# A change to a kernel

A Trainium2 kernel in Tile. Each change is traced through the code before it is run; then its result is given, and at the end why.

## The kernel

This version passes the check below. Parts that the changes do not touch are left out, as marked.

~~~python
import math
from contextlib import ExitStack
import concourse.bass as bass
import concourse.tile as tile
from concourse import mybir
from concourse._compat import with_exitstack
F32 = mybir.dt.float32
BF = mybir.dt.bfloat16
I32 = mybir.dt.int32
AF = mybir.ActivationFunctionType
OP = mybir.AluOpType
AX = mybir.AxisListType
PSUM = bass.MemoryType.PSUM
# ... lines 14 to 16 left out
def slot_caps(n_nodes, n_edges, folded):
    nb = -(-n_nodes // 128)
# ... lines 19 to 25 left out
    for b in range(nb):
# ... lines 27 to 31 left out
def kernel_body(ctx: ExitStack, tc: tile.TileContext, x, src, dst, xe, ea, t_emb,
# ... lines 33 to 36 left out
    ve, ac, pe, po, sy = nc.vector, nc.scalar, nc.tensor, nc.gpsimd, nc.sync
    N, D = x.shape
    E = src.shape[0]
    NB = -(-N // 128)
    NP = NB * 128
    LASTP = N - (NB - 1) * 128
    LB = NB - 1
    FOLD = NP - N if NB >= 12 else 0
    ORDER = [1, LB] + list(range(2, 8)) + [0] + list(range(8, LB)) if FOLD else list(range(NB))
    KB = slot_caps(N, E, FOLD)
    KMAX = max(KB)
    KTOP = KB[0] + 1 if FOLD else round(E / N + 2.8 * math.sqrt(E / N))
    KEYS = max(KTOP - KB[LB] + 1, 4)
    assert KMAX <= 64 and E > 128
    T = -(-E // 128)
    OHT = 26 if T % 26 == 0 else max(k for k in range(1, 27) if T % k == 0)
    EP = E + 128
    KP = -(-N // 256)
    NC = 2 * KP
    NN = 256 * KP
    FAR = NN
    GMAX = -(-KMAX // 4)
    SUMK = sum(KB)
    KOFF = [sum(KB[:b]) for b in range(NB)]
    ctx.enter_context(tc.manual_schedule())
    const = ctx.enter_context(tc.tile_pool(name="const", bufs=1))
# ... lines 63 to 65 left out
    def gather(o, table, idx, bound=None):
        r = po.indirect_dma_start(out=o, out_offset=None, in_=table,
# ... lines 68 to 71 left out
    def scatter(table, idx, i, bound=None, group=None):
        if group and group[-1] is last_dma[0]:
            po.memset(pad1, 0.0)
        r = po.indirect_dma_start(out=table, out_offset=bass.IndirectOffsetOnAxis(ap=idx, axis=0),
# ... lines 76 to 86 left out
    def bc(ap, n, d):
        return ap[:, :, None].to_broadcast([128, n, d])
# ... lines 89 to 92 left out
    cnt_d = dram("cnt", [NN, 1], I32)
    rk_d = dram("rk", [NN, 1], I32)
    xn_d = dram("xn", [NN, 130])
    b1_d = dram("b1t", [NN, 132])
# ... lines 97 to 99 left out
    eat_s = dram("eats", [NP, GMAX * 128], BF)
# ... lines 101 to 106 left out
    ov1_d = dram("ov1", [NP, 128])
# ... lines 108 to 112 left out
    def prs(t):
        return t.rearrange("p (k r) -> p k r" if len(t.shape) == 2 else "p (k r) c -> p k r c", r=2)
    def blk(t, b):
        return t[b * 128:(b + 1) * 128, :]
    def cst(name, shape, dt=F32):
        return const.tile(shape, dt, name=name)
    ident = cst("ident", [128, 128])
    identb = cst("identb", [128, 128], BF)
    ones = cst("ones", [128, 128])
    epsc = cst("epsc", [128, 1])
    iota_j = cst("iota_j", [128, 64])
    iota_b = cst("iota_b", [128, NC])
    pidx = cst("pidx", [128, 1])
    ltri = cst("ltri", [128, 128])
    caps_t = cst("caps", [128, NB])
    degT = cst("degT", [128, NB])
    startT = cst("startT", [128, NB], I32)
    nT = cst("nT", [128, NB], I32)
    nX = cst("nX", [128, 1], I32)
    permF = cst("permF", [128, NB, 3])
    mdegT = cst("mdegT", [128, NB])
    rdegT = cst("rdegT", [128, NB])
    pad1 = cst("pad1", [1, 1])
    idx_all = cst("idx_all", [128, SUMK], I32)
    unsT = cst("unsT", [128, 1])
    cumE = cst("cumE", [128, NB])
    cumI = cst("cumI", [128, NB])
    capE = cst("capE", [128, NB])
    regs = const.tile([1, 4], I32, name="regs")
    setup = ExitStack()
    wrk = setup.enter_context(tc.tile_pool(name="setup", bufs=1))
    hp = setup.enter_context(tc.tile_pool(name="hist", bufs=1))
    ppt = setup.enter_context(tc.tile_pool(name="ppt", bufs=2, space=PSUM))
# ... lines 146 to 154 stand in the diff
    dstX = hp.tile([128, T + 1], I32, name="dstX")
    dstT = dstX[:, :T]
    ve.memset(dstX[R0:128, E - 127 * T if rows1 == 127 else 0:], float(FAR))
    if rows1:
        sy.dma_start(dstX[:rows1, :], dap(dst, 0, [[T, rows1], [1, T + 1]]))
    for p in range(rows1, -(-E // T)):
        sy.dma_start(dstX[p:p + 1, :min(T + 1, E - p * T)], dap(dst, p * T, [[T, 1], [1, min(T + 1, E - p * T)]]))
    def row_tile(name, n):
        return cst(name, [128, n])
    def load_row(t, ap, n):
        sy.dma_start(t, dap(ap, 0, [[0, 128], [1, n]]))
    w1 = [cst(f"w1{i}", [128, 256]) for i in range(2)]
    wea = [cst(f"wea{i}", [128, 128]) for i in range(2)]
    def load_w1(i, w):
        sy.dma_start(w1[i][:, :128], w[0:128, :])
        sy.dma_start(w1[i][:, 128:], w[128:256, :])
        sy.dma_start(wea[i], dap(w, 256 * 128, [[0, 32], [128, 4], [1, 128]]))
    b1 = [row_tile("b11", 128), row_tile("b12", 128)]
    load_w1(0, c1_w1)
    load_row(b1[0], c1_b1, 128)
    xa = npl.tile([128, NC, 128], F32, name="xa")
    KF = N // 256
    if N < NN:
        po.memset(xa[:, 2 * KF:, :], 0.0)
    for k0, k1 in ((0, KF // 2), (KF // 2, KF)):
        if k1 > k0:
            sy.dma_start(prs(xa[:, 2 * k0:2 * k1, :]), nat(x, k0, k1, 0, 128))
    left = N - 256 * KF
    for r in range(2):
        n = (left + 1 - r) // 2
        if n:
            sy.dma_start(xa[:n, 2 * KF + r, :], dap(x, (256 * KF + r) * 128, [[256, n], [1, 128]]))
    jp = wrk.tile([128, 128], I32, name="jp")
    po.iota(jp, pattern=[[1, 128]], base=0, channel_multiplier=-1)
    po.iota(pidx, pattern=[[0, 1]], base=0, channel_multiplier=1, allow_small_or_imprecise_dtypes=True)
    po.iota(iota_b, pattern=[[1, NC]], base=0, channel_multiplier=0, allow_small_or_imprecise_dtypes=True)
    iota_p = hp.tile([128, 128], F32, name="iota_p")
    po.iota(iota_p, pattern=[[1, 128]], base=0, channel_multiplier=0, allow_small_or_imprecise_dtypes=True)
    iota_pb = hp.tile([128, 128], BF, name="iota_pb")
    po.iota(iota_pb, pattern=[[2, 128]], base=0, channel_multiplier=0, allow_small_or_imprecise_dtypes=True)
    po.iota(iota_j, pattern=[[1, 64]], base=0, channel_multiplier=0, allow_small_or_imprecise_dtypes=True)
    nnat = hp.tile([128, NC], F32, name="nnat")
    po.iota(nnat, pattern=[[256, KP], [1, 2]], base=0, channel_multiplier=2, allow_small_or_imprecise_dtypes=True)
    koff = sp.tile([128, KP], F32, name="koff")
    po.iota(koff, pattern=[[-256, KP]], base=0, channel_multiplier=0, allow_small_or_imprecise_dtypes=True)
    pI = wrk.tile([128, 3], I32, name="pI")
    po.iota(pI[:, 0:1], pattern=[[0, 1]], base=0, channel_multiplier=1)
    d4 = cst("d4", [128, 4])
    po.iota(d4, pattern=[[-32, 4]], base=0, channel_multiplier=1, allow_small_or_imprecise_dtypes=True)
    zi = wrk.tile([128, 5], I32, name="zi")
    po.memset(zi, 0.0)
    sy.dma_start(rec_d[E:E + 128, :], zi)
    z0 = cst("z0", [128, 272])
    po.memset(z0, 0.0)
    po.memset(z0[:, 256:264], -BIG)
    TH = -(-T // 4)
    rparts = []
    for t0 in range(0, T, TH):
        w = min(TH, T - t0)
        sr = rp.tile([128, TH], I32, name="sr", bufs=4)
        er = rp.tile([128, TH, 4], F32, name="er", bufs=4)
        ends = [min(max(E - p * T - t0, 0), w) for p in range(128)]
        nf = sum(1 for e in ends if e == w)
        if nf < 128:
            po.memset(sr, 0.0)
            po.memset(er, 0.0)
        if nf:
            sy.dma_start(sr[:nf, :w], dap(src, t0, [[T, nf], [1, w]]))
            sy.dma_start(er[:nf, :w, :], dap(ea, t0 * 4, [[T * 4, nf], [1, w * 4]]))
        e = ends[nf] if nf < 128 else 0
        if e:
            sy.dma_start(sr[nf:nf + 1, :e], dap(src, nf * T + t0, [[T, 1], [1, e]]))
            sy.dma_start(er[nf:nf + 1, :e, :], dap(ea, (nf * T + t0) * 4, [[T * 4, 1], [1, e * 4]]))
        rparts.append((t0, w, nf, e, sr, er))
    def fill(t, z, b0, nb):
        sy.dma_start(t[b0 * 128:(b0 + nb) * 128, :].rearrange("(b p) c -> p b c", p=128),
                     z[:, None, :].to_broadcast([128, nb, t.shape[1]]))
    def rep_row(name, ap, n):
        t = row_tile(name, n)
        load_row(t, ap, n)
        return t
    cg = [rep_row("cg1", c1_g, 128), rep_row("cg2", c2_g, 128)]
    cbt = [rep_row("cbt1", c1_bt, 128), rep_row("cbt2", c2_bt, 128)]
    def rec_store(k):
        t0, w, nf, e, sr, er = rparts[k]
        rc = rp.tile([128, TH, 5], I32, name="rc")
        ac.copy(rc[:, :w, 0], sr[:, :w])
        ac.copy(rc[:, :w, 1:5].bitcast(F32), er[:, :w, :])
        if nf:
            ac.dma_start(dap(rec_d, t0 * 5, [[T * 5, nf], [1, w * 5]]), rc[:nf, :w, :])
        if e:
            ac.dma_start(dap(rec_d, (nf * T + t0) * 5, [[T * 5, 1], [1, e * 5]]), rc[nf:nf + 1, :e, :])
    ve.tensor_scalar(ident, jp, 0.0, None, op0=OP.is_equal)
    up1 = hp.tile([128, 128], F32, name="up1")
    ve.tensor_scalar(up1, jp, 1.0, None, op0=OP.is_equal)
    dif = sp.tile([128, 128], F32, name="dif")
# ... lines 251 to 256 stand in the diff
    WIN = min(S2 + round(E / N + 6 * math.sqrt(E / N)), E)
    lvI = sp.tile([128, 2, S1], I32, name="lvI")
    heads = dstT.rearrange("p (a b) -> p a b", b=S2)[:, :, 0]
    ve.tensor_scalar(lvI[:, 0], heads, 7, None, op0=OP.arith_shift_right)
    ve.tensor_scalar(lvI[:, 1], heads, 127, None, op0=OP.bitwise_and)
    lv = sp.tile([128, 2, S1], BF, name="lv")
    ve.tensor_copy(lv, lvI)
    rs0 = sp.tile([128, 1], F32, name="rs0")
    ve.tensor_copy(rs0, dstT[:, 0:1])
    rel = sp.tile([128, KP], F32, name="rel")
    ve.tensor_scalar(rel, koff, rs0[:, 0:1], -1.0, op0=OP.add, op1=OP.max)
    relb = sp.tile([128, KP], BF, name="relb")
    ve.tensor_scalar(relb, rel, 256.0, None, op0=OP.min)
    lps = ppt.tile([128, 512], F32, name="tp")
    pe.matmul(lps[:, :2 * S1], lhsT=difb, rhs=lv.rearrange("p a b -> p (a b)"), start=True, stop=True)
    lvd = sp.tile([128, W1], BF, name="lvd")
    ve.memset(lvd[:, 0:1], 1.0)
    ve.tensor_copy(lvd[:, 1:], lps[:, :2 * S1])
    PB = min(512 // W1, -(-KP // 3))
    c2 = sp.tile([128, KP], F32, name="c2")
    cmp_ = sp.tile([128, KP, 128], BF, name="cmp")
    lt2 = sp.tile([128, PB, S1], F32, name="lt2")
    pos = hp.tile([128, KP], F32, name="pos")
    posI = sp.tile([128, KP], I32, name="posI")
    ent = sp.tile([128, KP, WIN], I32, name="ent")
    dst1 = dst.rearrange("(e o) -> e o", o=1)
    evn = prs(nnat)[:, :, 0]
    parts = [(k0, min(PB, KP - k0)) for k0 in range(0, KP, PB)]
    lbq = {}
    def level1(n):
        k0, nk = parts[n]
        ve.tensor_tensor(cmp_[:, k0:k0 + nk, :], slots(iota_pb, nk), bc(relb[:, k0:k0 + nk], nk, 128), OP.is_gt)
# ... lines 289 to 292 left out
    def level2(n):
        k0, nk = parts[n]
        qv = lbq.pop(n)
        l = lt2[:, :nk]
        ve.scalar_tensor_tensor(l, qv[:, :, 1:1 + S1], -128.0, bc(evn[:, k0:k0 + nk], nk, S1),
                                op0=OP.mult, op1=OP.add)
        ve.tensor_tensor(l, qv[:, :, 1 + S1:], l, OP.is_lt)
        ve.tensor_reduce(c2[:, k0:k0 + nk], l, AX.X, OP.add)
        o = pos[:, k0:k0 + nk]
        ve.scalar_tensor_tensor(o, qv[:, :, 0], float(S1), c2[:, k0:k0 + nk], op0=OP.mult, op1=OP.add)
        ve.tensor_scalar(o, o, float(S2), float(-(S1 + 1) * S2), op0=OP.mult, op1=OP.add)
        ve.tensor_scalar(o, o, 0.0, float(E - WIN), op0=OP.max, op1=OP.min)
        ve.tensor_copy(posI[:, k0:k0 + nk], o)
        for k in range(k0, k0 + nk):
            gather(ent[:, k, :], dst1, posI[:, k:k + 1])
    for n in range(len(parts) + 1):
        if n < len(parts):
            level1(n)
        if n:
            level2(n - 1)
    ik = hp.tile([128, KEYS, NC], BF, name="ik")
    po.iota(ik, pattern=[[1, KEYS], [0, NC]], base=0, channel_multiplier=0,
            allow_small_or_imprecise_dtypes=True)
    for b in range(NB):
        po.memset(caps_t[:, b:b + 1], float(KB[b]))
    if FOLD:
        po.memset(caps_t[:FOLD, 0:1], float(KB[0] + KB[LB]))
    lb = hp.tile([128, NC + 2], F32, name="lb")
    ve.memset(lb[:, NC:], float(E))
# ... lines 322 to 334 stand in the diff
    def center(t, n=128):
        m = cmt[:, :n // 16]
# ... lines 337 to 346 stand in the diff
        ve.bn_stats(bst[:, b, :], xa[:, b, :])
    for b in range(NC):
        ve.bn_aggr(bag[:, b, :], bst[:, b, :])
    neg = npl.tile([128, NC], F32, name="neg")
    ve.tensor_scalar(neg, bag[:, :, 0], -1.0, None, op0=OP.mult)
# ... lines 352 to 357 stand in the diff
    grps = [(b0, min(GR, NC - b0)) for b0 in range(0, NC, GR)]
    hts = {}
# ... lines 360 to 367 stand in the diff
        hts[k] = ht
# ... lines 369 to 375 stand in the diff
                      start=True, stop=True)
        for j in range(nb):
            ac.activation(ab[:, j, :], aps[:, j * 128:(j + 1) * 128], AF.Copy, scale=std[:, b0 + j:b0 + j + 1])
        for r in range(2):
            sy.dma_start(nat(b1_d, b0 // 2, (b0 + nb) // 2, 0, 128)[:, :, r], prs(ab[:, :nb, :])[:, :, r])
    ve.reciprocal(std, std)
    ve.tensor_copy(nrm[:, :, 0], std)
# ... lines 383 to 398 stand in the diff
    ve.tensor_scalar(pI[:, 2:3], pI[:, 2:3], 7, None, op0=OP.bitwise_and)
    pF = wrk.tile([128, 3], F32, name="pF")
    ve.tensor_copy(pF, pI)
    cge = wrk.tile([128, 2], F32, name="cge")
    ve.tensor_scalar(cge[:, 0:1], pF[:, 2:3], 2.5, -3.0, op0=OP.is_gt, op1=OP.mult)
    ve.tensor_scalar(cge[:, 1:2], pF[:, 2:3], 5.5, -3.0, op0=OP.is_gt, op1=OP.mult)
    ve.tensor_tensor(pF[:, 2:3], pF[:, 2:3], cge[:, 0:1], OP.add)
    ve.tensor_tensor(pF[:, 2:3], pF[:, 2:3], cge[:, 1:2], OP.add)
    pm3 = cst("pm3", [128, 3])
    ve.tensor_tensor(pm3, iota_j[:, :3], pF[:, 2:3].to_broadcast([128, 3]), OP.is_equal)
    im4 = cst("im4", [128, 4])
    ve.tensor_tensor(im4, iota_j[:, :4], pF[:, 1:2].to_broadcast([128, 4]), OP.is_equal)
    def part_rows(pool, o, w, n):
        r = pool.tile([128, 128], F32, name="prr")
        s = pool.tile([128, 128], F32, name="prs")
        ve.tensor_copy(r[:, :n], w)
        for k in range(3):
            h = pool.tile([128, 128], BF, name="prh")
            ve.tensor_copy(h[:, :n], r[:, :n])
            if k == 0:
                ve.tensor_scalar(s[:, :n], h[:, :n], pm3[:, 0:1], None, op0=OP.mult)
            else:
                ve.scalar_tensor_tensor(s[:, :n], h[:, :n], pm3[:, k:k + 1], s[:, :n], op0=OP.mult, op1=OP.add)
            ve.tensor_tensor(r[:, :n], r[:, :n], h[:, :n], OP.subtract)
        ve.tensor_tensor(o, bc(im4, 4, n), slots(s[:, :n], 4), OP.mult)
    wb = [cst("wb0", [128, 4, 128], BF), cst("wb1", [128, 4, 128], BF)]
    ewb = cst("ewb", [128, 4, 8], BF)
    center(wea[0])
    part_rows(wrk, wb[0], wea[0], 128)
# ... lines 428 to 440 left out
    def weights(pool, pp):
# ... lines 442 to 446 left out
        load_row(b1[1], c2_b1, 128)
# ... lines 448 to 465 left out
        yield
        for t, n in ((w2[0], 128), (b2[0], 128), (w1[1], 256), (b1[1], 128)):
            center(t, n)
# ... lines 469 to 471 left out
        ve.tensor_copy(tb, bc(tsil, 4, 128))
        yield
        tps = pp.tile([128, 512], F32, name="tp", bufs=3)
        for a in range(4):
            pe.matmul(tps[:, :128], lhsT=tb[:, a, :], rhs=tmw[:, a, :], start=(a == 0), stop=(a == 3))
        ve.tensor_tensor(trow, trow, tps[:, :128], OP.add)
        yield
        for t in (wea[1], w2[1], b2[1]):
            center(t)
        yield
        part_rows(pool, wb[1], wea[1], 128)
        yield
        part_rows(pool, ewb, ewr, 8)
        center(oww)
        center(obr)
        yield
        ve.tensor_scalar(qkvw[:, :128], qkvw[:, :128], 0.25, None, op0=OP.mult)
        ve.tensor_scalar(qkvb[:, :128], qkvb[:, :128], 0.25, None, op0=OP.mult)
        hm = pool.tile([128, 4], F32, name="hm")
        ve.tensor_scalar(hm, d4, 0.0, None, op0=OP.is_ge)
        ve.scalar_tensor_tensor(hm, d4, 31.5, hm, op0=OP.is_lt, op1=OP.mult)
        ve.tensor_tensor(hm, hm, aecol.to_broadcast([128, 4]), OP.mult)
        yield
        for i in range(3):
            tps = pp.tile([128, 512], F32, name="tp", bufs=3)
            pe.transpose(tps[:, :128], wl[:, i, :], ident)
            ac.copy(wsd[:, i * 128:(i + 1) * 128] if i < 2 else wed[:, :128], tps[:, :128])
            yield
        tps = pp.tile([128, 512], F32, name="tp", bufs=3)
# ... lines 501 to 508 stand in the diff
    un2 = hp.tile([128, 1], F32, name="un2")
    ve.tensor_reduce(un2, bad, AX.X, OP.max)
    ups = ppt.tile([128, 512], F32, name="tp")
    pe.matmul(ups[:, :1], lhsT=ones, rhs=un1, start=True, stop=False)
    pe.matmul(ups[:, :1], lhsT=ones, rhs=un2, start=False, stop=True)
    ve.tensor_scalar(unsT, ups[:, :1], 0.5, None, op0=OP.is_gt)
    ve.tensor_scalar(regs[0:1, 0:1], unsT[0:1, :], float(T), None, op0=OP.mult)
    ve.tensor_scalar(regs[0:1, 1:2], unsT[0:1, :], float(S2), None, op0=OP.mult)
    ve.tensor_scalar(ltri, jp, 0.0, None, op0=OP.is_gt)
    if FOLD:
        shm = hp.tile([128, 128], F32, name="shm")
        ve.tensor_scalar(shm, jp, float(LASTP), None, op0=OP.is_equal)
        lane = hp.tile([128, 3], F32, name="lane")
        ve.tensor_scalar(lane[:, 0:1], pidx, float(LASTP), None, op0=OP.is_ge)
        ve.tensor_scalar(lane[:, 1:2], lane[:, 0:1], -1.0, 1.0, op0=OP.mult, op1=OP.add)
        ve.tensor_scalar(lane[:, 2:3], lane[:, 0:1], float(KB[0]), None, op0=OP.mult)
    zb = hp.tile([128, NB], F32, name="zb")
    ve.memset(zb, 0.0)
    dn1 = hp.tile([128, 128], F32, name="dn1")
    ve.tensor_scalar(dn1, jp, -1.0, None, op0=OP.is_equal)
    wrp = hp.tile([128, 128], F32, name="wrp")
    ve.tensor_scalar(wrp, jp, 127.0, None, op0=OP.is_equal)
    linb = hp.tile([128, 128], BF, name="linb")
    ve.tensor_scalar(linb, jp, 0.0, None, op0=OP.is_le)
    ve.tensor_scalar(identb, jp, 0.0, None, op0=OP.is_equal)
    KC = min(512 // NC, KEYS)
    zk = hp.tile([128, KC * NC], F32, name="zk")
    ve.memset(zk, 0.0)
    padk = hp.tile([128, NC], F32, name="padk")
    ve.tensor_scalar(padk, nnat, N - 0.5, 2.0 * KEYS, op0=OP.is_gt, op1=OP.mult)
    padr = hp.tile([128, NC], F32, name="padr")
    ve.scalar_tensor_tensor(padr, nnat, N - 0.5, nnat, op0=OP.is_gt, op1=OP.mult)
    srch.close()
    n_uns = nc.values_load(regs[0:1, 0:1], min_val=0, max_val=T)
    n_cnt = nc.values_load(regs[0:1, 1:2], min_val=0, max_val=S2)
    ctr = cst("ctr", [128, 1])
    degc = hp.tile([128, NC], F32, name="degc")
    ve.memset(degc, 0.0)
    with tc.For_i(0, n_cnt) as ci:
        with tc.tile_pool(name="oh", bufs=1) as ohp, tc.tile_pool(name="ohps", bufs=1, space=PSUM) as ohps:
            dc = ohp.tile([128, OHT], I32, name="dc")
            ve.tensor_copy(dc, dstT[:, bass.ds(ci * OHT, OHT)])
            lo = ohp.tile([128, OHT], I32, name="lo")
            od = ohp.tile([128, OHT], I32, name="od")
            hi = ohp.tile([128, OHT], I32, name="hi")
            ve.tensor_scalar(lo, dc, 1, None, op0=OP.arith_shift_right)
            ve.tensor_scalar(lo, lo, 127, None, op0=OP.bitwise_and)
            ve.tensor_scalar(od, dc, 1, None, op0=OP.bitwise_and)
            ve.tensor_scalar(hi, dc, 8, None, op0=OP.arith_shift_right)
            lof = ohp.tile([128, OHT], F32, name="lof")
            odf = ohp.tile([128, OHT], F32, name="odf")
            hif = ohp.tile([128, OHT], F32, name="hif")
            ve.tensor_copy(lof, lo)
            ve.tensor_copy(odf, od)
            ve.tensor_copy(hif, hi)
            ve.scalar_tensor_tensor(hif, hif, 2.0, odf, op0=OP.mult, op1=OP.add)
            ol = ohp.tile([128, OHT, 128], BF, name="ol")
            oh = ohp.tile([128, OHT, NC], BF, name="ohh")
            ve.tensor_tensor(ol, bc(lof, OHT, 128), slots(iota_p, OHT), OP.is_equal)
            ve.tensor_tensor(oh, bc(hif, OHT, NC), slots(iota_b, OHT), OP.is_equal)
            dps = ohps.tile([128, NC], F32, name="dps")
# ... lines 570 to 579 stand in the diff
    pe.matmul(nps[:, :KP], lhsT=wrp, rhs=lbE[:, 1:], start=False, stop=True)
    deg = hp.tile([128, NC], F32, name="deg")
    lbv, degv, degcv = prs(lb[:, :NC]), prs(deg), prs(degc)
    ve.tensor_tensor(degv[:, :, 0], lbv[:, :, 1], lbv[:, :, 0], OP.subtract)
    ve.tensor_tensor(degv[:, :, 1], nps[:, :KP], lbv[:, :, 1], OP.subtract)
    dd = hp.tile([128, NC], F32, name="dd")
    ve.tensor_tensor(dd, degc, deg, OP.subtract)
    ve.scalar_tensor_tensor(deg, dd, unsT[:, 0:1], deg, op0=OP.mult, op1=OP.add)
    key = hp.tile([128, NC], F32, name="key")
    ve.tensor_scalar(key, deg, -1.0, float(KTOP), op0=OP.mult, op1=OP.add)
    keyb = hp.tile([128, NC], BF, name="keyb")
    ve.scalar_tensor_tensor(keyb, key, float(KEYS - 1), padk, op0=OP.min, op1=OP.max)
    rk = setup.enter_context(tc.tile_pool(name="rank", bufs=1))
    spr = setup.enter_context(tc.tile_pool(name="rankp", bufs=3, space=PSUM))
    ko = rk.tile([128, KEYS, NC], BF, name="ko")
    ve.tensor_tensor(ko, slots(keyb, KEYS), ik, OP.is_equal)
    si = rk.tile([128, KEYS, NC], F32, name="si")
    sif = si.rearrange("p a b -> p (a b)")
    kcs = [(c0, min(c0 + KC, KEYS)) for c0 in range(0, KEYS, KC)]
    def keysum(c0, c1, w):
        q = spr.tile([128, 512], F32, name="ks")
        pe.matmul(q[:, :(c1 - c0) * NC].rearrange("p (a b) -> p a b", b=NC), lhsT=w, rhs=ko[:, c0:c1, :],
                  start=True, stop=True)
        return q[:, :(c1 - c0) * NC]
    qs = [keysum(c0, c1, onesb) for c0, c1 in kcs]
    nat_steps(NAT0, NAT1)
    cd2 = hp.tile([128, KP], F32, name="cd2")
    ve.tensor_tensor(cd2, degcv[:, :, 0], degcv[:, :, 1], OP.add)
    pps = ppt.tile([128, 512], F32, name="tp")
    pe.matmul(pps[:, :KP], lhsT=ltri, rhs=cd2, start=True, stop=True)
    bef = hp.tile([128, KP], F32, name="bef")
    ac.copy(bef, pps[:, :KP])
    tps = ppt.tile([128, 512], F32, name="ap")
    pe.matmul(tps[:, :KP], lhsT=ones, rhs=cd2, start=True, stop=True)
    tot = hp.tile([128, KP], F32, name="tot")
    ac.copy(tot, tps[:, :KP])
    for q, (c0, c1) in zip(qs, kcs):
        f0, n = c0 * NC, (c1 - c0) * NC
        ve.tensor_tensor_scan(sif[:, f0:f0 + n], q, zk[:, :n], 0.0 if c0 == 0 else sif[:, f0 - 1:f0], OP.add, OP.add)
    for c0, c1 in kcs:
        q = keysum(c0, c1, linb)
# ... lines 621 to 626 stand in the diff
    rki = rk.tile([128, NC], I32, name="rki")
    ve.tensor_tensor(rki, rkf, padr, OP.add)
    rk4 = rk.tile([128, NC, 4], I32, name="rk4")
    po.tensor_copy(rk4, bc(rki, NC, 4))
    for r in range(2):
        sy.dma_start(nat(b1_d, 0, KP, 128, 132)[:, :, r].bitcast(I32), prs(rk4)[:, :, r])
    sy.dma_start(rk_d.rearrange("(k p r) o -> p k (r o)", p=128, r=2), prs(rki))
    rlI = rk.tile([128, 2, NC], I32, name="rlI")
    ve.tensor_scalar(rlI[:, 0], rki, 127, None, op0=OP.bitwise_and)
    ve.tensor_scalar(rlI[:, 1], rki, 7, None, op0=OP.arith_shift_right)
    rl = rk.tile([128, 2, NC], F32, name="rl")
    ve.tensor_copy(rl, rlI)
    vals = hp.tile([128, NC, 3], F32, name="vals")
    sc = hp.tile([128, NC], F32, name="scn")
    scv = prs(sc)
    run = hp.tile([128, KP], F32, name="run")
    ve.tensor_tensor_scan(run, tot, zb[:, :KP], 0.0, OP.add, OP.add)
    ve.tensor_tensor(run, run, tot, OP.subtract)
    ve.tensor_tensor(scv[:, :, 0], run, bef, OP.add)
    ve.tensor_tensor(scv[:, :, 1], scv[:, :, 0], degcv[:, :, 0], OP.add)
    ve.tensor_tensor(sc, sc, lb[:, :NC], OP.subtract)
    ve.scalar_tensor_tensor(sc, sc, unsT[:, 0:1], lb[:, :NC], op0=OP.mult, op1=OP.add)
    ve.tensor_copy(vals[:, :, 0], nnat)
    ve.tensor_copy(vals[:, :, 1], sc)
    ve.tensor_copy(vals[:, :, 2], deg)
    stI = hp.tile([128, NC], I32, name="stI")
    ve.tensor_copy(stI, sc)
    sy.dma_start(cnt_d.rearrange("(k p r) o -> p k (r o)", p=128, r=2), prs(stI))
    pmp = setup.enter_context(tc.tile_pool(name="pmp", bufs=1, space=PSUM))
    pps = pmp.tile([128, NB, 3], F32, name="pmps")
    olr = setup.enter_context(tc.tile_pool(name="olr", bufs=3))
    for b0, b1_ in [(0, 2)] + [(b, min(b + 8, NC)) for b in range(2, NC, 8)]:
        nb = b1_ - b0
        oh = olr.tile([128, 8, NB], F32, name="oh")
        ve.tensor_tensor(oh[:, :nb], bc(rl[:, 1, b0:b1_], nb, NB), slots(iota_b[:, :NB], nb), OP.is_equal)
        ov = olr.tile([128, 8, NB, 3], F32, name="ov")
        for z in (1, 2):
            po.tensor_tensor(ov[:, :nb, :, z], oh[:, :nb], bc(vals[:, b0:b1_, z], nb, NB), OP.mult)
        for b in range(b0, b1_):
            ac.activation(ov[:, b - b0, :, 0], oh[:, b - b0, :], AF.Copy, scale=vals[:, b, 0:1])
        ol = olr.tile([128, 8, 128], F32, name="ol")
        ve.tensor_tensor(ol[:, :nb], bc(rl[:, 0, b0:b1_], nb, 128), slots(iota_p, nb), OP.is_equal)
        for b in range(b0, b1_):
            pe.matmul(pps.rearrange("p a b -> p (a b)"), lhsT=ol[:, b - b0, :],
                      rhs=ov[:, b - b0].rearrange("p a b -> p (a b)"), start=(b == 0), stop=(b == NC - 1))
# ... lines 672 to 675 left out
    dl = hp.tile([128, NB], F32, name="dl")
    ve.tensor_tensor(dl, degT, caps_t, OP.subtract)
    dps = ppt.tile([128, 512], F32, name="tp")
    pe.transpose(dps[:NB, :128], dl, ident)
    mxd = hp.tile([128, 1], F32, name="mxd")
    ve.memset(mxd, 0.0)
    ve.tensor_reduce(mxd[:NB, :], dps[:NB, :128], AX.X, OP.max)
# ... lines 683 to 685 left out
    pe.matmul(ops_[:, :NB], lhsT=mxb, rhs=ident[:, :NB], start=True, stop=True)
    ovn = hp.tile([128, NB], F32, name="ovn")
    ve.tensor_scalar(ovn, ops_[:, :NB], 0.0, None, op0=OP.max)
    ve.tensor_tensor_scan(cumI, ovn, zb, 0.0, OP.add, OP.add)
    ve.tensor_copy(regs[0:1, 2:3], cumI[0:1, NB - 1:NB])
    ve.tensor_tensor(cumE, cumI, ovn, OP.subtract)
    ve.tensor_tensor(capE, caps_t, cumE, OP.subtract)
    if FOLD:
# ... lines 694 to 699 left out
        ve.tensor_tensor(fv[:, 2:3], fps[:, 2:3], lane[:, 2:3], OP.subtract)
# ... lines 701 to 704 left out
    ve.tensor_scalar(mdegT, degT, 1.0, None, op0=OP.min)
    ve.tensor_scalar(rdegT, degT, 1.0, None, op0=OP.max)
    ve.reciprocal(rdegT, rdegT)
    setup.close()
    n_over = nc.values_load(regs[0:1, 2:3], min_val=0, max_val=E)
    ve.memset(ctr, 0.0)
    with tc.For_i(0, n_uns):
        with tc.tile_pool(name="us", bufs=1) as up, tc.tile_pool(name="usp", bufs=1, space=PSUM) as upp:
# ... lines 713 to 740 left out
            ve.tensor_reduce(tot_, eq, AX.X, OP.add)
            after = up.tile([128, 1], F32, name="after")
            ve.tensor_tensor(t1, eq, ltri, OP.mult)
            ve.tensor_reduce(after, t1, AX.X, OP.add)
# ... lines 745 to 747 left out
            ve.tensor_tensor(bef, tot_, after, OP.subtract)
# ... lines 749 to 759 left out
            ve.tensor_scalar(after, after, 0.5, 1.0e7, op0=OP.is_gt, op1=OP.mult)
# ... lines 761 to 767 left out
            scatter(cnt_d, wi, nwi, bound=NN - 1)
    def ov_unit(up):
        ge = up.tile([128, NB], F32, name="ge")
        lt = up.tile([128, NB], F32, name="lt")
        ve.tensor_scalar(ge, cumE, ctr[:, 0:1], None, op0=OP.is_le)
        ve.tensor_scalar(lt, cumI, ctr[:, 0:1], None, op0=OP.is_gt)
        ve.tensor_tensor(ge, ge, lt, OP.mult)
        rb = up.tile([128, 1], F32, name="rb")
        ve.tensor_tensor(lt, ge, iota_b[:, :NB], OP.mult)
        ve.tensor_reduce(rb, lt, AX.X, OP.add)
# ... lines 778 to 780 left out
        ve.tensor_reduce(jj, lt, AX.X, OP.add)
# ... lines 782 to 784 left out
        pa = up.tile([128, NB, 3], F32, name="pa")
        ve.tensor_tensor(pa, permF, bc(ge, NB, 3), OP.mult)
        pf = up.tile([128, 3], F32, name="pf")
        ve.tensor_reduce(pf, pa.rearrange("p b c -> p c b"), AX.X, OP.add)
# ... lines 789 to 801 left out
        ve.tensor_scalar(ctr, ctr, 1.0, None, op0=OP.add)
# ... lines 803 to 817 left out
    def ov_loop(body):
        ve.memset(ctr, 0.0)
        with tc.For_i(0, n_over):
            with tc.tile_pool(name="ou", bufs=1) as up, tc.tile_pool(name="oup", bufs=1, space=PSUM) as upp:
                body(up, upp)
    def gn_rstd(up, g, w, name):
# ... lines 824 to 826 left out
        ve.tensor_reduce(v, g16(sq), AX.X, OP.add)
        ac.activation(v, v, AF.Sqrt, scale=1.0 / 16.0, bias=epsc)
# ... lines 829 to 831 left out
    def ov_conv(i, btab, ov):
        def body(up, upp):
            ri, pr, si_, rr, mk, nmk = ov_unit(up)
            a = up.tile([128, 128], F32, name="oa")
            if i == 0:
                xg = up.tile([128, 130], F32, name="oxg")
                gather(xg, xn_d, pr[:, 0:1])
                h = up.tile([128, 128], F32, name="oh0")
                ac.activation(h, xg[:, :128], AF.Relu, scale=xg[:, 128:129], bias=xg[:, 129:130])
# ... lines 841 to 845 left out
                pe.matmul(ap_, lhsT=hs, rhs=w1[0][:, :128], start=True, stop=True)
                ve.tensor_tensor(a, ap_, b1[0], OP.add)
# ... lines 848 to 859 left out
            ve.tensor_tensor(g16(g), g16(g), bc(r, 8, 16), OP.mult)
# ... lines 861 to 866 left out
    def merge(up, lg, mk, nmk, o_m, o_s, h, nm):
# ... lines 868 to 871 left out
        ve.tensor_tensor(co, o_m, mn, OP.subtract)
        ac.activation(co, co, AF.Exp)
        pw = up.tile([128, h], F32, name=nm + "pw")
        ve.tensor_tensor(pw, lg, mn, OP.subtract)
# ... lines 876 to 883 left out
    def accum(up, o, v, co, pw, h, nm):
        t = up.tile([128, 128], F32, name=nm + "t")
        ve.tensor_tensor(hd(o, h), hd(o, h), bc(co, h, 128 // h), OP.mult)
        ve.tensor_tensor(hd(t, h), hd(v, h), bc(pw, h, 128 // h), OP.mult)
        ve.tensor_tensor(o, o, t, OP.add)
    def ov_attn():
        def body(up, upp):
# ... lines 891 to 902 left out
            ve.tensor_reduce(lg, g16(q), AX.X, OP.add)
# ... lines 904 to 910 left out
        ve.scalar_tensor_tensor(t, t, 0.2, t, op0=OP.mult, op1=OP.max)
# ... lines 912 to 944 left out
    def run_pass(fetch, gath, pre, first, mid, block, second, summed, final, ahead, extra=None):
# ... lines 946 to 951 left out
        def fetch_to(n):
            while fetched[0] < min(n, NB - 1):
                fetched[0] += 1
                preps.append(fetch(ORDER[fetched[0]]))
                next(preps[-1])
# ... lines 957 to 960 left out
        def step(gens, turn=True):
            for g in list(gens):
# ... lines 963 to 966 left out
                try:
                    state[g] = next(g)
# ... lines 969 to 973 left out
        def turned():
            for g in [g for g in fins if state.get(g) == TURN]:
                state[g] = next(g)
# ... lines 977 to 993 left out
        for t, (b, i, k0, k1, last) in enumerate(chunks):
# ... lines 995 to 1007 left out
            for _ in range(-(-len(pend) // left)):
# ... lines 1009 to 1046 left out
    def runs(k0, k1, n, m=None):
# ... lines 1048 to 1055 left out
    def group_norm(pool, m, g, bt, nm, rstd=None):
        r = rstd if rstd is not None else gn_rstd(pool, m, 128, nm)
        ve.tensor_tensor(g16(m), g16(m), bc(r, 8, 16), OP.mult)
        ve.tensor_tensor(m, m, g, OP.mult)
        ve.tensor_tensor(m, m, bt, OP.add)
    def conv_pass(i, btab, ov):
        with tc.tile_pool(name=f"cb{i}", bufs=5) as cb, \
                tc.tile_pool(name=f"cg{i}", bufs=17) as cgp, tc.tile_pool(name=f"cs{i}", bufs=4) as cs, \
                tc.tile_pool(name=f"cp{i}", bufs=2, space=PSUM) as cp:
# ... lines 1065 to 1067 left out
            def fetch(b):
# ... lines 1069 to 1071 left out
                et = cb.tile([128, GMAX * 128], BF, name="et")
# ... lines 1073 to 1076 left out
                if i == 0:
                    for t, c0 in ((ov2_d, 0), (ov3_d, 128), (ov4_d, 0)):
                        fill(t, z0[:, c0:c0 + t.shape[1]], b, 1)
# ... lines 1080 to 1082 left out
                    gather(xg, xn_d, nX if FOLD and b == LB else nT[:, b:b + 1])
                    sy.dma_start(blk(x_s, b), xg[:, :128])
                    yield
                    ac.copy(idx_all[:, KOFF[b]:KOFF[b] + K], rt[:, :K, 0])
                    h = cb.tile([128, 128], F32, name="h0")
                    ac.activation(h, xg[:, :128], AF.Relu, scale=xg[:, 128:129], bias=xg[:, 129:130])
                    sy.dma_start(blk(h0_s, b), h)
                    e = rt[:, :K4, 1:5].bitcast(F32)
                    es = cb.tile([128, GMAX * 4, 8, 4], BF, name="es", bufs=2)
# ... lines 1092 to 1094 left out
                    ve.tensor_tensor(rv, e, es[:, :K4, 0, :], OP.subtract)
                    ve.tensor_copy(es[:, :K4, 3, :], rv)
                    ve.tensor_tensor(rv, rv, es[:, :K4, 3, :], OP.subtract)
# ... lines 1098 to 1102 left out
                    yield
# ... lines 1104 to 1108 left out
                    for g0 in range(0, G, 8):
                        g1 = min(G, g0 + 8)
                        tp = cp.tile([128, 512], F32, name="tp", bufs=3)
                        tb = tp.bitcast(BF)
# ... lines 1113 to 1116 left out
                        yield
                    tp = cp.tile([128, 512], F32, name="tp", bufs=3)
                    pe.matmul(tp[:, :128], lhsT=ht, rhs=w1[0][:, :128], start=True, stop=True)
                    a = cb.tile([128, 128], F32, name="a1")
                    ve.tensor_tensor(a, tp[:, :128], b1[0], OP.add)
                    S["a"] = a
                    yield
                    sy.dma_start(blk(eat_s, b)[:, :128 * G], et[:, :128 * G])
                else:
# ... lines 1126 to 1130 left out
                    yield
# ... lines 1132 to 1160 left out
            def mid(b, c, k0, k1):
# ... lines 1162 to 1165 left out
                ve.tensor_reduce(S["var"][:, k0 * 8:k1 * 8],
                                 S["sq"][:, :w].rearrange("p w (a b) -> p (w a) b", b=16), AX.X, OP.add)
            def block0(b):
                v = st[b]["var"][:, :KB[b] * 8]
                ac.activation(v, v, AF.Sqrt, scale=1.0 / 16.0, bias=epsc)
# ... lines 1171 to 1173 left out
            def second(b, c, k0, k1, last):
# ... lines 1175 to 1180 left out
                en = po if spare(b, c) else ve
# ... lines 1182 to 1196 left out
            def final(b):
# ... lines 1198 to 1204 left out
                ac.activation(m, b2[i], AF.Copy, scale=mdegT[:, b:b + 1])
                if FOLD and b == LB:
                    yield
                    p0 = cp.tile([128, 512], F32, name="tp", bufs=3)
                    pe.transpose(p0[:, :128], at, ident)
                    yield HOLD
# ... lines 1211 to 1213 left out
                yield
                p1 = cp.tile([128, 512], F32, name="tp", bufs=3)
                pe.matmul(p1[:, :128], lhsT=at, rhs=w2[i], start=True, stop=True)
                yield HOLD
# ... lines 1218 to 1220 left out
                yield
                v = cs.tile([128, 8], F32, name="fv")
                ve.tensor_reduce(v, g16(sq), AX.X, OP.add)
                yield TURN
                ac.activation(v, v, AF.Sqrt, scale=1.0 / 16.0, bias=epsc)
                yield
# ... lines 1227 to 1229 left out
                yield
# ... lines 1231 to 1233 left out
                yield HOLD
                ht = cs.tile([128, 128], F32, name="fht")
                ac.copy(ht, p2[:, :128])
                yield
                p3 = cp.tile([128, 512], F32, name="tp", bufs=3)
                if i == 0:
                    pe.matmul(p3[:, :256], lhsT=ht, rhs=w1[1], start=True, stop=True)
                    yield HOLD
                    ab = cs.tile([128, 256], F32, name="fab")
                    ve.tensor_tensor(ab[:, :128], p3[:, :128], b1[1], OP.add)
                    ac.copy(ab[:, 128:], p3[:, 128:256])
                    sy.dma_start(blk(a2_s, b), ab[:, :128])
                    sy.dma_start(blk(b2_d, b), ab[:, 128:])
                else:
                    sy.dma_start(blk(h2_s, b), m)
                    pe.matmul(p3[:, :384], lhsT=ht, rhs=qkvw, start=True, stop=True)
                    yield HOLD
                    ab = cs.tile([128, 384], F32, name="fab")
                    ve.tensor_tensor(ab, p3[:, :384], qkvb, OP.add)
                    sy.dma_start(blk(q_s, b), ab[:, :128])
                    sy.dma_start(blk(kv_d, b), ab[:, 128:])
            run_pass(fetch, gath, pre, first, mid, (block0, block1), second, summed, final, 4,
                     weights(cs, cp) if i == 0 else None)
    def soft_a(pool, L, P, n, K, H, ov_m, nm, kept_m=None):
        ve.tensor_copy(L[:, :, K, :], ov_m)
        mx = pool.tile([128, n, H], F32, name=nm + "mx")
        ve.tensor_reduce(mx, L.rearrange("p n k h -> p n h k"), AX.X, OP.max)
        if kept_m is not None:
            ve.tensor_copy(kept_m, mx)
        for z in range(n):
            ve.tensor_tensor(L[:, z], L[:, z], mx[:, z, None, :].to_broadcast([128, K + 1, H]), OP.subtract)
        ac.activation(P, L, AF.Exp)
    def soft_b(pool, P, n, K, H, kmask, ov_s, nm, kept_s=None):
        for z in range(n):
            ve.tensor_tensor(P[:, z, :K, :], P[:, z, :K, :], bc(kmask[z], K, H), OP.mult)
        s = pool.tile([128, n, H], F32, name=nm + "s")
        ve.tensor_reduce(s, P[:, :, :K, :].rearrange("p n k h -> p n h k"), AX.X, OP.add)
# ... lines 1271 to 1281 left out
    def attn_pass():
        with tc.tile_pool(name="ab", bufs=5) as cb, tc.tile_pool(name="ag", bufs=13) as cgp, \
                tc.tile_pool(name="as", bufs=4) as cs, tc.tile_pool(name="ap", bufs=2, space=PSUM) as cp:
            st = {}
            def fetch(b):
                K = KB[b]
                G = -(-K // 4)
                et = cb.tile([128, GMAX * 128], BF, name="et", bufs=3)
# ... lines 1290 to 1297 left out
                yield
# ... lines 1299 to 1306 left out
                yield
# ... lines 1308 to 1312 left out
            def pre(b, c, k0, k1):
                pass
            def first(b, c, k0, k1):
# ... lines 1316 to 1323 left out
                ve.tensor_reduce(S["L"][:, k0 * 8:k1 * 8],
                                 t[:, :w].rearrange("p w (a b) -> p (w a) b", b=16), AX.X, OP.add)
            def mid(b, c, k0, k1):
                pass
            def view(S, n, K):
                return S[n][:, :(K + 1) * 8].rearrange("p (n k h) -> p n k h", n=1, h=8)
            def block0(b):
# ... lines 1331 to 1337 left out
                ve.tensor_tensor(L[:, 0, :K, :], L[:, 0, :K, :], bc(S["mk"][:, :K], K, 8), OP.mult)
                ve.tensor_tensor(L[:, 0, :K, :], L[:, 0, :K, :], bc(nm[:, :K], K, 8), OP.add)
# ... lines 1340 to 1343 left out
            def block1(b):
# ... lines 1345 to 1350 left out
                ve.tensor_tensor(g16(t), g16(S["ov"][:, :128]), bc(P[:, 0, K, :], 8, 16), OP.mult)
# ... lines 1352 to 1371 left out
            def final(b):
# ... lines 1373 to 1379 left out
                if "keep" in S:
                    yield
                    p0 = cp.tile([128, 512], F32, name="tp")
                    pe.transpose(p0[:, :128], at, ident)
                    yield HOLD
                    kt = S["keep"]
                    ve.tensor_tensor(g16(kt[:, :128]), g16(p0[:, :128]), bc(kt[:, 136:144], 8, 16), OP.mult)
                    keep(ov3_d, kt)
                yield
                p1 = cp.tile([128, 512], F32, name="tp")
                pe.matmul(p1[:, :128], lhsT=at, rhs=oww, start=True, stop=True)
                yield
# ... lines 1392 to 1395 left out
                yield
                v = cs.tile([128, 8], F32, name="fv")
                ve.tensor_reduce(v, g16(sq), AX.X, OP.add)
                ac.activation(v, v, AF.Sqrt, scale=1.0 / 16.0, bias=epsc)
                yield
# ... lines 1401 to 1408 left out
                ac.activation(sm[:, 2:3], sm[:, 1:2], AF.Sqrt, bias=epsc)
                yield
# ... lines 1411 to 1413 left out
                ac.activation(h4, m, AF.Relu, scale=sm[:, 2:3], bias=sm[:, 3:4])
                yield
# ... lines 1416 to 1419 left out
                yield
                p3 = cp.tile([128, 512], F32, name="tp")
                pe.matmul(p3[:, :256], lhsT=ht, rhs=wsd, start=True, stop=True)
                yield
# ... lines 1424 to 1430 left out
                ve.tensor_reduce(hs[:, 128:], hd(t[:, 0], 4), AX.X, OP.add)
                ve.tensor_reduce(xd[:, 128:], hd(t[:, 1], 4), AX.X, OP.add)
# ... lines 1433 to 1435 left out
    def l1_pass(xtab):
        with tc.tile_pool(name="lb", bufs=4) as cb, tc.tile_pool(name="lx", bufs=2) as cx, \
                tc.tile_pool(name="lg", bufs=11) as cgp, \
                tc.tile_pool(name="ls", bufs=2) as cs, tc.tile_pool(name="lp", bufs=2, space=PSUM) as cp:
            st = {}
            grp = []
            def fetch(b):
# ... lines 1443 to 1450 left out
                ve.tensor_tensor(sf[:, 2:3], sf[:, 0:1], sf[:, 1:2], OP.subtract)
# ... lines 1452 to 1463 left out
                yield
# ... lines 1465 to 1495 left out
                    hp_ = cp.tile([128, 3, 132], F32, name="hp", bufs=3)
# ... lines 1497 to 1510 left out
            def block0(b):
# ... lines 1512 to 1516 left out
                for z in range(2):
                    leaky(L[:, z, :K, :])
                    ve.tensor_tensor(L[:, z, :K, :], L[:, z, :K, :], bc(S["mk"][:, z, :K], K, 4), OP.mult)
                    ve.tensor_tensor(L[:, z, :K, :], L[:, z, :K, :], bc(nm[:, z, :K], K, 4), OP.add)
# ... lines 1521 to 1523 left out
            def block1(b):
# ... lines 1525 to 1532 left out
                for z in range(2):
                    ve.tensor_tensor(hd(t[:, z], 4), hd(S["ov"][:, z * 128:(z + 1) * 128], 4),
                                     bc(P[:, z, K, :], 4, 32), OP.mult)
# ... lines 1536 to 1557 left out
            def final(b):
# ... lines 1559 to 1561 left out
                if "keep" in S:
                    kt = S["keep"]
                    ve.tensor_tensor(o, o, S["acc2"][:, :128], OP.add)
                    for z, a in enumerate((S["acc"], S["acc2"])):
                        k = kt[:, z * 128:(z + 1) * 128]
                        ve.tensor_tensor(k, a[:, :128], S["t"][:, z], OP.add)
                        ve.tensor_tensor(hd(k, 4), hd(k, 4), bc(kt[:, 264 + 4 * z:268 + 4 * z], 4, 32), OP.mult)
                    keep(ov4_d, kt)
                scatter(out, nT[:, b:b + 1], o, bound=N - 1, group=grp)
                yield
            run_pass(fetch, gath, pre, first, mid, (block0, block1), second, summed, final, 2)
    ov_conv(0, b1_d, ov1_d)
    conv_pass(0, b1_d, ov1_d)
# ... lines 1575 to 1608 left out
~~~

## The check

Each version is built for the chip and then run in the instruction-level simulator with its race detector on. The run must end, and the outputs must be finite and agree with the reference within bounds. A version can fail by a data race, a semaphore race, a deadlock, NaN or inf, wrong values, a read of memory that it has not written, or a refusal by the build. The simulator fills memory that was never written with NaN and refuses most reads of bytes that still belong to an earlier tile. Tile gives a tile its slot at its first write; tiles of one tag take their slots in the order in which the code first writes them, while other ready work may be reordered; a deadlock over slots is found when the kernel is built. The race detector takes semaphore waits and drains, with what follows from them, as order. Queue order serves between TensorE's matmuls and transposes, except in the row-tile case below; on another engine it does not order a compute instruction's write after an earlier compute instruction's read, whatever the distance. It also counts as data races, when nothing orders them, two engines on one PSUM bank and 32-partition quadrant, reads included; two matmuls from different row tiles of one tiling mode into one bank and quadrant; and two Pool instructions in which different Q7 cores both read or both write the same 16 partitions, the cores being counted from each operand's start partition. A wait on an engine's compute instruction covers its earlier compute instructions. Most reads of SBUF or PSUM bytes last written under another tensor's name are refused, padding included.

## Change 1, to the kernel above

~~~diff
--- before.py
+++ after.py
@@ -146,9 +146,9 @@
     NAT0, NAT1 = 4, 8
     npl = setup.enter_context(tc.tile_pool(name="nat", bufs=1))
     npr = setup.enter_context(tc.tile_pool(name="natr", bufs=2))
+    rp = setup.enter_context(tc.tile_pool(name="recp", bufs=2))
     srch = ExitStack()
     sp = srch.enter_context(tc.tile_pool(name="srch", bufs=1))
-    rp = srch.enter_context(tc.tile_pool(name="recp", bufs=2))
     spp = srch.enter_context(tc.tile_pool(name="srchp", bufs=3, space=PSUM))
     rows1 = (E - 1) // T
     R0 = min(96, rows1 // 32 * 32)
@@ -251,6 +251,11 @@
     ve.tensor_tensor(dif, ident, up1, OP.subtract)
     difb = sp.tile([128, 128], BF, name="difb")
     ve.tensor_copy(difb, dif)
+    uns = sp.tile([128, T], I32, name="uns")
+    po.tensor_tensor(uns, dstT, dstX[:, 1:], OP.subtract)
+    unj = sp.tile([128, T], BF, name="unj")
+    un1 = hp.tile([128, 1], F32, name="un1")
+    ac.activation(unj, uns, AF.Relu, accum_out=un1)
     S1 = OHT
     S2 = T // S1
     W1 = 1 + 2 * S1
@@ -322,13 +327,18 @@
     cnt3 = hp.tile([128, NC], F32, name="cnt3")
     X3 = 4
     lt3 = sp.tile([128, X3, 2, WIN], F32, name="lt3")
+    KA = KP // 2
+    half = hp.tile([128, NC], F32, name="half")
+    ve.tensor_scalar(half, nnat, -1.0, 0.5, op0=OP.mult, op1=OP.add)
+    for k in range(2 * KA):
+        sg = sp.tile([128, WIN], BF, name="sg", bufs=2)
+        ac.activation(sg, ent[:, k // 2, :], AF.Sign, bias=half[:, k:k + 1], accum_out=cnt3[:, k:k + 1])
     def level3(k0):
         k1 = min(k0 + X3, KP)
         n = k1 - k0
         ve.tensor_tensor(lt3[:, :n], ent[:, k0:k1, None, :].to_broadcast([128, n, 2, WIN]),
                          prs(nnat)[:, k0:k1, :, None].to_broadcast([128, n, 2, WIN]), OP.is_lt)
         ve.tensor_reduce(prs(cnt3)[:, k0:k1], lt3[:, :n], AX.X, OP.add)
-        ve.tensor_tensor(prs(lb[:, :NC])[:, k0:k1], prs(cnt3)[:, k0:k1], bc(pos[:, k0:k1], n, 2), OP.add)
     ve.memset(ones, 1.0)
     ve.memset(epsc, 1e-5)
     cmt = cst("cmt", [128, 16])
@@ -337,10 +347,6 @@
         ve.tensor_reduce(m, g16(t), AX.X, OP.add)
         ve.tensor_scalar(m, m, 1.0 / 16.0, None, op0=OP.mult)
         ve.tensor_tensor(g16(t), g16(t), bc(m, n // 16, 16), OP.subtract)
-    center(w1[0], 256)
-    center(b1[0])
-    for k in range(len(rparts)):
-        rec_store(k)
     bst = npl.tile([128, NC, 6], F32, name="bst")
     bag = npl.tile([128, NC, 2], F32, name="bag")
     for b in range(NC):
@@ -352,6 +358,8 @@
     std = npl.tile([128, NC], F32, name="std")
     nrm = npl.tile([128, NC, 2], F32, name="nrm")
     ac.activation(std, bag[:, :, 1], AF.Sqrt, bias=epsc)
+    center(w1[0], 256)
+    center(b1[0])
     onesb = hp.tile([128, 128], BF, name="onesb")
     ve.memset(onesb, 1.0)
     GR = 4
@@ -360,8 +368,10 @@
     def nat_in(k):
         b0, nb = grps[k]
         tps = ppt.tile([128, 512], F32, name="tp")
+        if k < NAT0:
+            for b in range(b0, b0 + nb):
+                ac.activation(xa[:, b, :], xa[:, b, :], AF.Identity, bias=neg[:, b:b + 1])
         for b in range(b0, b0 + nb):
-            ac.activation(xa[:, b, :], xa[:, b, :], AF.Identity, bias=neg[:, b:b + 1])
             pe.transpose(tps[:, (b - b0) * 128:(b - b0 + 1) * 128], xa[:, b, :], ident)
         ht = npr.tile([128, 512], F32, name="ht")
         ac.activation(ht[:, :nb * 128], tps[:, :nb * 128], AF.Relu)
@@ -369,7 +379,7 @@
     def nat_out(k):
         b0, nb = grps[k]
         ht = hts.pop(k)
-        ab = npr.tile([128, GR, 128], F32, name="ab")
+        ab = npr.tile([128, GR, 128], F32, name="ab", bufs=4)
         aps = ppt.tile([128, 512], F32, name="ap")
         for j in range(nb):
             pe.matmul(aps[:, j * 128:(j + 1) * 128], lhsT=ht[:, j * 128:(j + 1) * 128], rhs=w1[0][:, 128:],
@@ -383,16 +393,15 @@
     ve.tensor_tensor(nrm[:, :, 1], neg, std, OP.mult)
     for r in range(2):
         sy.dma_start(nat(xn_d, 0, KP, 128, 130)[:, :, r], prs(nrm)[:, :, r])
-    uns = sp.tile([128, T], BF, name="uns")
-    ve.tensor_tensor(uns, dstT, dstX[:, 1:], OP.is_gt)
-    un1 = hp.tile([128, 1], F32, name="un1")
-    ve.tensor_reduce(un1, uns, AX.X, OP.max)
     def nat_steps(k0, k1):
         for k in range(k0, min(k1, len(grps) + 1)):
             if k < len(grps):
                 nat_in(k)
             if k:
                 nat_out(k - 1)
+            if k > NAT0:
+                for _ in range(2):
+                    next(cps, None)
     nat_steps(0, NAT0)
     ve.tensor_scalar(pI[:, 1:2], pI[:, 0:1], 5, None, op0=OP.arith_shift_right)
     ve.tensor_scalar(pI[:, 2:3], pI[:, 0:1], 2, None, op0=OP.arith_shift_right)
@@ -501,8 +510,10 @@
         pe.matmul(tps[:, :4], lhsT=wl[:, 2, :], rhs=hm, start=True, stop=True)
         ac.copy(wed[:, 128:], tps[:, :4])
         yield
-    for k in range(0, KP, X3):
+    for k in range(KA, KP, X3):
         level3(k)
+    ve.tensor_scalar(cnt3[:, :2 * KA], cnt3[:, :2 * KA], -0.5, 0.5 * WIN, op0=OP.mult, op1=OP.add)
+    ve.tensor_tensor(prs(lb[:, :NC]), prs(cnt3), bc(pos, KP, 2), OP.add)
     bad = hp.tile([128, KP], F32, name="bad")
     ve.tensor_scalar(bad, prs(cnt3)[:, :, 1], WIN - 0.5, None, op0=OP.is_gt)
     ve.scalar_tensor_tensor(bad, pos, float(E - WIN), bad, op0=OP.is_lt, op1=OP.mult)
@@ -570,10 +581,20 @@
             for t in range(OHT):
                 pe.matmul(dps, lhsT=ol[:, t, :], rhs=oh[:, t, :], start=(t == 0), stop=(t == OHT - 1))
             ve.tensor_tensor(degc, degc, dps, OP.add)
-    sy.dma_start(xn_d[:N, 0:128], x)
-    for n in range(N, NN, 128):
-        sy.dma_start(xn_d[n:min(n + 128, NN), 0:128], z0[:min(128, NN - n), :128])
-    fill(ov1_d, z0[:, :128], 0, NB)
+    for b0, nb in grps[NAT0:]:
+        po.tensor_tensor(xa[:, b0:b0 + nb, :], xa[:, b0:b0 + nb, :], bc(neg[:, b0:b0 + nb], nb, 128), OP.add)
+    def copies():
+        XR = 1024
+        for n in range(0, N, XR):
+            sy.dma_start(xn_d[n:min(n + XR, N), 0:128], x[n:min(n + XR, N), :])
+            if n == 0:
+                for m in range(N, NN, 128):
+                    sy.dma_start(xn_d[m:min(m + 128, NN), 0:128], z0[:min(128, NN - m), :128])
+            yield
+        for b in range(0, NB, 8):
+            fill(ov1_d, z0[:, :128], b, min(8, NB - b))
+            yield
+    cps = copies()
     lbE = lb.rearrange("p (k r) -> p k r", r=2)[:, :, 0]
     nps = ppt.tile([128, 512], F32, name="tp")
     pe.matmul(nps[:, :KP], lhsT=dn1, rhs=lbE[:, :KP], start=True, stop=False)
@@ -621,6 +642,10 @@
         f0, n = c0 * NC, (c1 - c0) * NC
         ve.tensor_tensor(sif[:, f0:f0 + n], sif[:, f0:f0 + n], q, OP.subtract)
     nat_steps(NAT1, len(grps) + 1)
+    for _ in cps:
+        pass
+    for k in range(len(rparts)):
+        rec_store(k)
     ve.tensor_tensor(si, si, ko, OP.mult)
     rkf = rk.tile([128, NC], F32, name="rkf")
     ve.tensor_reduce(rkf, si.rearrange("p k b -> p b k"), AX.X, OP.add)
~~~

### Trace

1. Hunks in order.
   - The `recp` pool moves from `srch` to `setup`.
   - `uns` becomes int32 on Pool; `unj` and `un1` come from a ScalarE Relu with `accum_out`.
   - `half` and a loop of `Sign` ACTIVATEs (tag `sg`, 2 slots) fill `cnt3[:, :2*KA]`; the `lb` write leaves `level3`.
   - `center(w1[0])` and `center(b1[0])` move below `std`; `rec_store` leaves this place.
   - `nat_in` subtracts the mean on ScalarE only for `k < NAT0`.
   - Tag `ab` gets 4 slots.
   - The old `uns`/`un1` block goes; `nat_steps` pulls from `cps`.
   - `level3` starts at `KA`, followed by a conversion of `cnt3` and one whole `lb` write.
   - Pool adds `neg` to the later groups; the `xn_d` and `ov1_d` fills become a generator.
   - The generator's rest and `rec_store` run after the last `nat_steps`.

2. Pool lifetimes. `rp` is opened after `npr` and before `srch`'s pools, so `srch.close()` still pops the topmost pools (`sp`, `spp`). `rk`, `spr`, `pmp` and `olr` open on top later. `rec_store` now runs after `srch.close()`; are `sr` and `er` still live? Yes: `rp` belongs to `setup`, and `setup.close()` stands much further down. `TH = -(-T // 4)` gives at most 4 parts, and `sr`, `er` have `bufs=4`, so no part's slot is taken by another. `rc` has 2 slots: part 2 waits for part 0's store, which waits on its copies. No cycle.

3. SBUF space. `rp` costs TH*(4*4 + 4*16 + 2*20) = 120*TH bytes per partition, now coexisting with `rk` and `olr` instead of only with `sp`. `ab` grows by 2*4*128*4 = 4096 bytes. The values of N and E are not printed, so the total cannot be formed; this stays a residual risk of a build refusal.

4. `uns`. `po.tensor_tensor(uns, dstT, dstX[:, 1:], OP.subtract)` reads columns 0..T-1 and 1..T, all SBUF and int32, so Pool may take it. Is column T written in each row? For E = 128T, `rows1` = 127: rows 0..126 load T+1 columns, row 127 loads T, and its last column is covered by `ve.memset(dstX[R0:128, E - 127 * T ...:], float(FAR))` with R0 = 96. Otherwise the memset starts at column 0 on partitions from R0, and `R0 <= rows1`. Covered.

5. Meaning of `un1`. Sorted neighbours give a difference <= 0, real minus FAR is negative and FAR minus FAR is 0, so Relu sums to 0. Any descent contributes at least 1. Differences stay far below 2^24, so even fp32 arithmetic is exact. The sum is nonnegative, and `ups > 0.5` gives the same flag as the old maximum did. The accumulator is fp32 (`un1` F32); only the discarded `unj` is bf16.

6. `Sign` count. For column k, `ent[:, k // 2, :]` pairs with `nnat[:, k]` = 256*(k//2) + k%2 + 2p, matching `prs(nnat)[:, k0:k1]` in `level3`. The argument is ent - nnat + 0.5, which is never 0: ent <= nnat-1 gives at most -0.5, ent >= nnat gives at least 0.5. The sum is WIN - 2c, and `-0.5 * sum + 0.5 * WIN` returns c exactly. Could results add up across instructions? The Trainium skill says the accumulator output sums an instruction's results along the free dim; each call has its own one-column destination. It does not describe a carry from one ACTIVATE to the next, and no printed line asks for one.

7. Coverage of `cnt3`. With KP = 5 for illustration, KA = 2: ScalarE writes columns 0..3; `level3(2)` has k1 = min(6, 5) = 5 and writes pairs 2, 3 and 4. With KP = 40, KA = 20: ScalarE writes 0..39, and `level3` at 20, 24, ..., 36 writes the rest. The conversion touches only `[:, :2 * KA]`. `prs(lb[:, :NC])` and `bc(pos, KP, 2)` are both [128, KP, 2]. `bad` follows the conversion, and the first printed reads of `lb` (`lbE`, `lbv`) come later. The ACT-to-DVE order is a tile dependency on `cnt3`.

8. Can the `Sign` loop block? It waits for the `ent` gathers, which wait for `posI` on VectorE. `level1` and `level2` stand before it in the code, so whatever ScalarE does for them is already ahead in its queue. `sg` slots are written on one engine and read by nobody. `half` is written on VectorE just before. No wait leads forward.

9. `center` move. Its operands are `w1[0]`, `b1[0]` and `cmt`; the first printed use of the right half of `w1[0]` is in `nat_out`, whose first call is in `nat_steps(0, NAT0)`, below the new place. `std` needs only `epsc` and `bag`, both written above.

10. Mean subtraction. Groups 0..3 get the ScalarE Identity in `nat_in`, all within `nat_steps(0, 4)`. Groups 4 and up get the Pool add once, after the degree loop, and `nat_steps(NAT0, NAT1)` comes after it. Is a group centred twice or missed? `k < NAT0` and `grps[NAT0:]` partition the list, so neither. The Pool operands are `xa` and `neg`, both in SBUF, shape [128, nb, 128], in place element for element, all from partition 0, so each Q7 core keeps to its own partitions. `bn_stats` reads of `xa` and the PE transposes are ordered by tile dependencies.

11. `cps` as a name. `nat_steps(0, NAT0)` has k at most 3, so `k > NAT0` is false and the unbound name is never looked up. For k = 5, 6, 7 it is bound, and later steps draw two each. `next(cps, None)` tolerates exhaustion, and `for _ in cps: pass` drains the rest.

12. Copies. Row chunks of 1024 cover 0..N, the last ending at `min(n + XR, N)`. Pad rows N..NN are written in the first trip. `fill` covers blocks in eights with `min(8, NB - b)`. Columns 0..127 of `xn_d` do not overlap the `nrm` columns 128..129. The readers, in `ov_conv` and `conv_pass`, come after the drain. The body of `dram` is left out, but reads and writes name the same tensors as previously.

13. `rec_d`. Its main stores move below the last `nat_steps`. The only other printed write is rows E..E+127, disjoint. Its readers are in left-out lines of later loops and passes; printed code between the old and new places does not read it.

14. `ab` with 4 slots only loosens reuse. PSUM tags and bank counts are unchanged; the transposes and matmuls write the same tiles with the same flags.

15. Weighing. No data, ordering or value fault follows from the printed lines. The riskiest new access is the late read of `sr` and `er` by `rec_store`, closed by `rp = setup.enter_context(...)`. The open item is SBUF space while `rp` overlaps `olr` and `rk`. The forecast is a pass.

Verdict before the run: it passes the check (chance of passing: 82 in 100).

### Result

The version passed the check.

## Why change 1 passed

A near version was refused by the build:

~~~text
AssertionError: tensor_tensor on nc.gpsimd: is_gt with in0 dt.int32, in1 dt.int32 and out dt.bfloat16 has no Pool-engine datapath: with a floating-point out the Pool engine runs only pow, or add, subtract and mult on floating-point inputs (neuron-cc: NCC_IBIR766 "the Pool engine only supports pow/add/subtract/mult for float TensorTensor", or NCC_IXCG966 / NCC_IXCG083 when in0 is a 32- or 64-bit integer); use nc.vector.tensor_tensor
  line 1631, in kernel: kernel_body(tc, *args)
  line 255, in kernel_body: po.tensor_tensor(uns, dstT, dstX[:, 1:], OP.is_gt)
~~~

From that version to this one:

~~~diff
--- before.py
+++ after.py
@@ -147,7 +147,7 @@
     npl = setup.enter_context(tc.tile_pool(name="nat", bufs=1))
     npr = setup.enter_context(tc.tile_pool(name="natr", bufs=2))
+    rp = setup.enter_context(tc.tile_pool(name="recp", bufs=2))
     srch = ExitStack()
     sp = srch.enter_context(tc.tile_pool(name="srch", bufs=1))
-    rp = srch.enter_context(tc.tile_pool(name="recp", bufs=2))
     spp = srch.enter_context(tc.tile_pool(name="srchp", bufs=3, space=PSUM))
     rows1 = (E - 1) // T
@@ -252,9 +252,9 @@
     difb = sp.tile([128, 128], BF, name="difb")
     ve.tensor_copy(difb, dif)
-    uns = sp.tile([128, T], BF, name="uns")
-    po.tensor_tensor(uns, dstT, dstX[:, 1:], OP.is_gt)
+    uns = sp.tile([128, T], I32, name="uns")
+    po.tensor_tensor(uns, dstT, dstX[:, 1:], OP.subtract)
     unj = sp.tile([128, T], BF, name="unj")
     un1 = hp.tile([128, 1], F32, name="un1")
-    ac.activation(unj, uns, AF.Copy, accum_out=un1)
+    ac.activation(unj, uns, AF.Relu, accum_out=un1)
     S1 = OHT
     S2 = T // S1
~~~

The change could most easily have broken where the unsorted-edge test moves from VectorE to Pool. The passing form is `po.tensor_tensor(uns, dstT, dstX[:, 1:], OP.subtract)` with `uns` declared `I32`: inputs and output share one 32-bit integer dtype. The near version wrote `OP.is_gt` from two int32 inputs into a bfloat16 `uns`, and the build refused exactly that line: with a floating-point output Pool runs only pow, or add, subtract and mult on floating-point inputs. The rule comes from the message; the Trainium skill's GPSIMD page speaks only of an exact integer add.

The flag keeps its meaning because `AF.Relu` replaced `AF.Copy`: an ascending pair gives a difference of at most 0 and is clipped, a descent adds at least 1, so `un1` is positive exactly when some neighbour descends. With `Copy`, negative differences in the same row could have cancelled it (not run).

The near version also opened `rp` inside `srch`, while `rec_store` allocates `rc` after `srch.close()`. `rp = setup.enter_context(...)` keeps `sr`, `er` and `rc` valid there. Its build stopped at the earlier line, so that fault is not shown by its message (likely, not run).

On a chip. No chip run of this version is shown, and a pass in the simulator leaves that open.

The trace in hindsight. The forecast was right. Steps 2, 4 and 5 decided it: the pool's owner, the operands of `uns` and the Relu count. Step 4 reached Pool legality with "all SBUF and int32, so Pool may take it", which is true of the passing line but leaves out that the operator and output dtype decide it. Step 3's open doubt about SBUF space, `120*TH` bytes plus 4096, is settled by the build passing. Step 12 rested on the left-out body of `dram`, step 13 on left-out readers of `rec_d`; the pass bears both out in the simulator. Recounted: 4*4 + 4*16 + 2*20 = 120; `ab` grows by 2 slots of 2048 bytes; KP = 5 gives KA = 2. One clause of step 4 is false: for 127T < E < 128T, `rows1` is still 127 and the memset starts at column E - 127*T, not at column 0; row 127 loads exactly the columns before it, so the coverage still holds.

To carry over. When an elementwise op moves to Pool, check operator, input dtypes and output dtype together; when a helper's call moves past a pool's close, check which stack owns the tiles it reads and allocates.
